# A change to a kernel

A Trainium2 kernel in raw Bass. Each change is traced through the code before it is run; then its result is given, and at the end why.

## The inputs

From the reference program:

~~~python
kernel_name = 'mk_adj_preln_d1_adj_256_2d266e'
_drawn_inputs = setup_inputs
def setup_inputs(seed: int = 0):
    np.random.seed(seed)
    _w = jnp.asarray
    def _rec_inputs():
        import jax
        import jax.numpy as jnp
        _gk = jax.random.key(seed)
        x = -0.0002928 + 1 * jax.random.normal(jax.random.fold_in(_gk, 1), (32, 512, 256), jnp.float32)
        _w = (1.0 + jnp.arange(512, dtype=jnp.float32)) ** -0.5
        _w = _w / _w.mean()
        _pij = jnp.clip(0.0078125 * _w[:, None] * _w[None, :], 0.0, 1.0)
        _a = jax.random.uniform(jax.random.fold_in(_gk, 2), (32, 512, 512)) < _pij
        adj = _a.astype(jnp.int32)
        return x, adj
    x, adj = _rec_inputs()
    def _L0_gnn_setup():
        import jax, jax.numpy as jnp
        import numpy as np
        OUT = 256
        NUM_LAYERS = 3
        def _gru_cell(inp, h, w_ih, w_hh, b_ih, b_hh):
            gi = inp @ w_ih.T + b_ih
            gh = h @ w_hh.T + b_hh
            i_r, i_z, i_n = jnp.split(gi, 3, axis=-1)
            h_r, h_z, h_n = jnp.split(gh, 3, axis=-1)
            r = jax.nn.sigmoid(i_r + h_r)
            z = jax.nn.sigmoid(i_z + h_z)
            n = jnp.tanh(i_n + r * h_n)
            return (1.0 - z) * n + z * h
        key = jax.random.key(seed)
        ks = jax.random.split(key, 8)
        B, N, D = (32, 512, 256)
        x = jax.random.normal(ks[0], (B, N, D), dtype=jnp.float32)
        adj = jax.random.randint(ks[1], (B, N, N), 0, 2, dtype=jnp.int32)
        s = 1.0 / np.sqrt(OUT)
        weight = jax.random.uniform(ks[2], (NUM_LAYERS, OUT, OUT), jnp.float32, -s, s)
        w_ih = jax.random.uniform(ks[3], (3 * OUT, OUT), jnp.float32, -s, s)
        w_hh = jax.random.uniform(ks[4], (3 * OUT, OUT), jnp.float32, -s, s)
        b_ih = jax.random.uniform(ks[5], (3 * OUT,), jnp.float32, -s, s)
        b_hh = jax.random.uniform(ks[6], (3 * OUT,), jnp.float32, -s, s)
        return {'x': x, 'adj': adj, 'weight': weight, 'w_ih': w_ih, 'w_hh': w_hh, 'b_ih': b_ih, 'b_hh': b_hh}
    _L0_gnn_all = _L0_gnn_setup()
    _L0_gnn_in = {k: v for k, v in _L0_gnn_all.items() if k in ('weight', 'w_ih', 'w_hh', 'b_ih', 'b_hh', )}
    del _L0_gnn_all
    return {
        "x": x,
        "adj": adj,
        "L0_gnn_weight": _L0_gnn_in["weight"],
        "L0_gnn_w_ih": _L0_gnn_in["w_ih"],
        "L0_gnn_w_hh": _L0_gnn_in["w_hh"],
        "L0_gnn_b_ih": _L0_gnn_in["b_ih"],
        "L0_gnn_b_hh": _L0_gnn_in["b_hh"],
    }
def setup_inputs(seed=0):
    import zlib
    import numpy as np
    out = dict(_drawn_inputs(seed))
    spreads = {}
    factors = {'L0_gnn_b_hh': 3.304}
    for name, (base, spread) in spreads.items():
        noise = np.random.default_rng([zlib.crc32(name.encode()), seed]).standard_normal(out[name].shape)
        drawn = base * np.exp(spread * noise) if base else spread * noise
        out[name] = jnp.asarray(drawn.astype(out[name].dtype))
    for name, factor in factors.items():
        out[name] = (out[name] * factor).astype(out[name].dtype)
    return out
~~~

## The kernel

This version passes the check below. Parts that the changes do not touch are left out, as marked.

~~~python
from contextlib import ExitStack
import concourse.bass as bass
from concourse import mybir
F32 = mybir.dt.float32
F16 = mybir.dt.float16
I32 = mybir.dt.int32
ALU = mybir.AluOpType
ACT = mybir.ActivationFunctionType
AX = mybir.AxisListType
P = 128
H_SCALE = 2.0 ** 3
AGG_SCALE = 2.0
W_SCALE = 2.0 ** 12
LN_EPS = 1e-5
WARM_UP = 40
POW2_BITS = 0x7F800000
def gnn_kernel(nc, x, adj, w_t, wih_t, whh_t, bih, bhh, out):
    B, N, D = x.shape
    LAYERS = w_t.shape[0]
    GATES = wih_t.shape[1]
    SC = N // P
    DC = D // P
    GC = GATES // P
    HN = N // 2
    FORMS = 4
    BLOCKS = 7
    G = 3
    PAIRS = B // 2
    ITEMS = 2 * LAYERS
    WCOLS = GATES // 2
    WPRODS = LAYERS * DC * 2
    PER_LAYER = DC * 2
    TURNS_PER_PAIR = 2 * LAYERS
    ctx = ExitStack()
    with ctx:
        def sb(name, shape, dt):
            return ctx.enter_context(nc.sbuf_tensor(name, shape, dt))
        def bank(name, shape, dt):
            return ctx.enter_context(nc.psum_tensor(name, shape, dt))
        def sem(name):
            return ctx.enter_context(nc.semaphore(name))
# ... lines 42 to 44 left out
        HALF = DC * HN
# ... lines 46 to 49 left out
        c22_sb = stage[:, spare + 2 * HALF:spare + 3 * HALF].rearrange("p (g t) -> p g t", g=DC)
# ... lines 51 to 53 left out
        wh_hi = sb("wh_hi", [P, BLOCKS, G, P], F16)
        wh_lo = sb("wh_lo", [P, BLOCKS, G, P], F16)
# ... lines 56 to 108 left out
        T1, T3, T2, T4 = range(FORMS)
# ... lines 110 to 114 left out
        a_ps = bank("a_ps", [P, DC, HN], F32)
        b_ps = bank("b_ps", [P, DC, HN], F32)
        p_ps = bank("p_ps", [P, DC, HN], F32)
        an_ps = bank("an_ps", [P, DC, HN], F32)
        bn_ps = bank("bn_ps", [P, DC, HN], F32)
        pn_ps = bank("pn_ps", [P, DC, HN], F32)
# ... lines 121 to 178 left out
        agg_lo_ready = sem("agg_lo_ready")
        ta_ready = [sem(f"ta_ready{k}") for k in range(FORMS)]
        ta_hi_ready = [sem(f"ta_hi_ready{k}") for k in range(FORMS)]
        ta_lo_ready = [sem(f"ta_lo_ready{k}") for k in range(FORMS)]
# ... lines 183 to 190 left out
        m1n_ready = sem("m1n_ready")
        m5_ready = sem("m5_ready")
        m5n_ready = sem("m5n_ready")
# ... lines 194 to 198 left out
        u2n_ready = sem("u2n_ready")
        u4_ready = sem("u4_ready")
        u4n_ready = sem("u4n_ready")
        u3_ready = sem("u3_ready")
        u3n_ready = sem("u3n_ready")
        c22_ready = sem("c22_ready")
        c22n_ready = sem("c22n_ready")
        rz11_ready = sem("rz11_ready")
        rz12_ready = sem("rz12_ready")
# ... lines 208 to 214 left out
        pre_ready = [[sem(f"pre_ready{j}{t}") for t in range(2)] for j in range(2)]
# ... lines 216 to 221 left out
        def graphs(p, m):
            return 2 * p + (m + 1)
        def loads(p):
            return 16 * p + 16
        def halves(p, q, j):
            return DC * ITEMS * p + (DC * q + j + 1)
        def items(p, q):
            return ITEMS * p + (q + 1)
        def cols(t):
            return slice(t * HN, (t + 1) * HN)
        def state(m, l, early):
            return hT[m] if l > 0 or early else h0T[m]
        def quarters(t):
            return t[:, :, :].rearrange("p c (k n) -> p (c k) n", n=HN)
        def raw(t, j, d):
            return t.rearrange("p c (g j i) -> p c g j i", g=G, i=P)[:, d, :, j, :]
        def raw_top(t, d):
            return t.rearrange("p c (g j i) -> p c g j i", g=G, i=P)[:, d, :, 0, :]
        def form_count(l, k):
            return k if l == 0 else FORMS + l
        def before(p, q):
            return (p, q - 1) if q > 0 else (p - 1, ITEMS - 1)
        def following(p, q):
            return (p, q + 1) if q < ITEMS - 1 else (p + 1, 0)
        def fin_turns(p):
            return 16 * 2 * (p + 1)
        def turns(p, l):
            return 16 * (TURNS_PER_PAIR * p + 2 * (l + 1))
        def product(n):
            l, c, g = n // PER_LAYER, n // 2 % DC, n % 2
            return l, c, slice(g * WCOLS, (g + 1) * WCOLS)
        def product_bank(n):
            return prod_ps[n % len(prod_ps)][:, 0:WCOLS]
        block = ctx.enter_context(nc.Block())
        @block.sync
        def _(sp):
            def graph(t, p, m):
                return t[bass.ds(2 * p + m, 1)].rearrange("b (c p) f -> (b p) c f", p=P)
            def load_adj(p, m):
                sp.dma_start(adj_in[m][:, :, :], graph(adj, p, m)).then_inc(adj_loaded[m], 16)
            def load_x(p, m):
                if p > 0:
                    sp.wait_ge(ln_centered, SC * graphs(p - 1, m))
                sp.dma_start(x_in[m][:, :, :], graph(x, p, m)).then_inc(x_loaded[m], 16)
            def store(p, m):
                sp.wait_ge(out_added, 2 * graphs(p, m))
                sp.dma_start(graph(out, p, m), x_out[m][:, :, :]).then_inc(stored[m], 16)
            def turn_h0(p, m, first=False):
                if not first:
                    sp.wait_ge(n12_ready, items(p - 1, ITEMS - 2 + m))
# ... lines 272 to 283 left out
            def turn_fin(p, m):
                for done, fin, tr in ((h_hi_ready, fin_hi[m], hT_hi[m][1]), (h_lo_ready, fin_lo[m], hT_lo[m][1])):
                    sp.wait_ge(done, items(p, ITEMS - 2 + m))
                    sp.dma_start_transpose(fin[:, :, :, :].rearrange("p d c i -> p (d c) i"),
                                           tr[:, :, :].rearrange("p d n -> p (d n)")).then_inc(fin_turned[m], 16)
            def load_xo(p, m, first):
                if not first:
                    sp.wait_ge(stored[m], loads(p - 1))
                sp.dma_start(x_out[m][:, :, :], graph(x, p, m)).then_inc(xo_loaded[m], 16)
            def pair(p, first=False, last=False):
                turn_h0(p, 1, first)
                if first:
# ... lines 296 to 343 left out
        def _(pool):
# ... lines 345 to 352 left out
            def rstd(p, m):
                pool.wait_ge(ln_eps_added, graphs(p, m))
                pool.tensor_tensor(ln_rstd[m][:, :], ln_ve[m][:, :], minus_half[:, :],
                                   ALU.pow).then_inc(ln_rstd_ready, 1)
            def sum_h0(p, m, first=False):
                if not first:
                    pool.wait_ge(h_new, items(p - 1, m))
                pool.wait_ge(turned[m], turns(p, 0))
                pool.tensor_tensor(state(m, 0, first)[:, :, :], hT_hi[m][0][:, :, :], hT_lo[m][0][:, :, :],
                                   ALU.add).then_inc(h0_summed, 1)
            def state_lo(p, q):
                l, m = q // 2, q % 2
                pool.wait_ge(h_hi_ready, items(p, q))
                pool.tensor_tensor(hT_lo[m][(l + 1) % 2][:, :, :], hT[m][:, :, :], hT_hi[m][(l + 1) % 2][:, :, :],
                                   ALU.subtract).then_inc(h_lo_ready, 1)
            def ta_low(p, q, k):
                pool.wait_ge(ta_hi_ready[k], items(p, q))
                pool.tensor_tensor(ta_lo[:, k, :], ta_sb[:, k, :], ta_hi[:, k, :],
                                   ALU.subtract).then_inc(ta_lo_ready[k], 1)
            def th13_low(p, q):
                pool.wait_ge(th13_hi_ready, items(p, q))
                pool.tensor_tensor(th_lo[:, 0:2, :], th_sb[:, 0:2, :], th_hi[:, 0:2, :],
                                   ALU.subtract).then_inc(th13_lo_ready, 1)
            def th24_low(p, q):
                pool.wait_ge(th24_hi_ready, items(p, q))
                pool.tensor_tensor(th_lo[:, 2:4, :], th_sb[:, 2:4, :], th_hi[:, 2:4, :],
                                   ALU.subtract).then_inc(th24_lo_ready, 1)
            def form_low(k):
                pool.wait_ge(form_hi_ready, k + 1)
                pool.tensor_tensor(wx_lo[:, 0, 3 + k, :, :], form_sb[:, k, :, :], wx_hi[:, 0, 3 + k, :, :],
                                   ALU.subtract).then_inc(form_lo_ready, 1)
            def formh_low(k):
                pool.wait_ge(formh_hi_ready, k + 1)
                pool.tensor_tensor(wh_lo[:, 3 + k, :, :], formh_sb[k], wh_hi[:, 3 + k, :, :],
                                   ALU.subtract).then_inc(formh_lo_ready, 1)
            def forms_low(l):
                pool.wait_ge(form_hi_ready, FORMS + l)
                pool.tensor_tensor(wx_lo[:, l, 3:3 + FORMS, :, :], form_sb[:, :, :, :], wx_hi[:, l, 3:3 + FORMS, :, :],
                                   ALU.subtract).then_inc(form_lo_ready, 1)
            def ln_lo(p, m):
                pool.wait_ge(ln_hi_ready, graphs(p, m))
                pool.tensor_tensor(nat_lo[m][:, :, :, :], ln_y[m][:, :, :, :], nat_hi[m][:, :, :, :],
                                   ALU.subtract).then_inc(ln_lo_ready, 1)
            def fin_sum(p, m):
                pool.wait_ge(fin_turned[m], fin_turns(p))
                pool.tensor_tensor(ln_y[m][:, :, :, :], fin_hi[m][:, :, :, :], fin_lo[m][:, :, :, :],
                                   ALU.add).then_inc(fin_summed, 1)
            def first_item():
                th24_low(0, 0)
                ta_low(0, 0, T1)
                ta_low(0, 0, T2)
                formh_low(2)
                form_low(2)
                ta_low(0, 0, T3)
                ln_lo(0, 1)
                formh_low(3)
# ... lines 409 to 412 left out
            def item(p, q, first, last):
                l, m = q // 2, q % 2
                th24_low(p, q)
                ta_low(p, q, T1)
                ta_low(p, q, T2)
                ta_low(p, q, T3)
                if q == 0:
                    sum_h0(p, 1)
                if q == ITEMS - 1 and not last:
                    sum_h0(p + 1, 0)
                state_lo(*before(p, q))
                ta_low(p, q, T4)
                if q < ITEMS - 1 or not last:
                    th13_low(*following(p, q))
                if q < 2 and not first:
                    fin_sum(p - 1, m)
                if l == LAYERS - 1 and not last:
                    ln_lo(p + 1, m)
                if q in (1 if first else 0, 3) and not last:
                    rstd(p + 1, q // 2)
                if first and q % 2 == 1 and l + 1 < LAYERS:
                    forms_low(l + 1)
                if q == ITEMS - 1 and last:
                    fin_sum(p, 0)
            def pair(p, first=False, last=False):
                for q in range(1 if first else 0, ITEMS):
                    item(p, q, first, last)
# ... lines 440 to 455 left out
        def _(act):
            def ln_center(p, m):
                act.wait_ge(ln_nb_ready, graphs(p, m))
                for c in range(SC):
                    act.activation(ln_y[m][:, :, c, :], x_in[m][:, c, :].rearrange("p (d i) -> p d i", i=P), ACT.Relu,
                                   bias=ln_nb[m][:, c:c + 1], scale=ln_rs[m][:, c:c + 1]).then_inc(ln_centered, 1)
            def ln_hi(p, m):
                act.wait_ge(ln_centered, SC * graphs(p, m))
                act.activation(nat_hi[m][:, :, :, :], ln_y[m][:, :, :, :], ACT.Copy).then_inc(ln_hi_ready, 1)
            def state_hi(p, q, first):
                l, m = q // 2, q % 2
                act.wait_ge(h_new, items(p, q))
                if l == 0 and not first:
                    act.wait_ge(fin_turned[m], fin_turns(p - 1))
                act.activation(hT_hi[m][(l + 1) % 2][:, :, :], hT[m][:, :, :], ACT.Copy).then_inc(h_hi_ready, 1)
            def ta_high(p, q, k):
                act.wait_ge(ta_ready[k], items(p, q))
                act.activation(ta_hi[:, k, :], ta_sb[:, k, :], ACT.Copy).then_inc(ta_hi_ready[k], 1)
            def th13_high(p, q):
                act.wait_ge(th13_ready, items(p, q))
                act.activation(th_hi[:, 0:2, :], th_sb[:, 0:2, :], ACT.Copy).then_inc(th13_hi_ready, 1)
            def th24_high(p, q):
                act.wait_ge(th4_ready, items(p, q))
                act.activation(th_hi[:, 2:4, :], th_sb[:, 2:4, :], ACT.Copy).then_inc(th24_hi_ready, 1)
            def r_gate(src, j, t):
                act.activation(r_sb[:, j, cols(t)], src[:, 0, :], ACT.Sigmoid, bias=bsum[:, j:j + 1],
                               scale=gate_unscale[:, 0:1]).then_inc(r_sig[j][t], 1)
            def z_gate(src, j, t):
                act.activation(z_sb[:, j, cols(t)], src[:, 1, :], ACT.Sigmoid, bias=bsum[:, DC + j:DC + j + 1],
                               scale=gate_unscale[:, 0:1]).then_inc(z_sig[j][t], 1)
            def tanh(j, part=slice(0, N)):
                act.activation(n_sb[:, j, part], pre_sb[:, j, part], ACT.Tanh,
                               bias=bih_sb[:, 2 * DC + j:2 * DC + j + 1],
                               scale=gate_unscale[:, 0:1]).then_inc(n_tanh, 1)
            def agg_high_first(p, q):
                act.wait_ge(agg_ready, halves(p, q, 0))
                act.activation(c12_sb[:, :], agg_ps[:, 0, HN:N], ACT.Copy,
                               scale=AGG_SCALE / H_SCALE).then_inc(c12_ready, 1)
                act.activation(agg_hi[:, 0, 0:HN], agg_ps[:, 0, 0:HN], ACT.Copy,
                               scale=AGG_SCALE / H_SCALE).then_inc(agg_hi_ready, 1)
            def agg_high_second(p, q):
                act.wait_ge(agg_ready, halves(p, q, 1))
                act.activation(agg_hi[:, 1, :], agg_ps[:, 1, :], ACT.Copy,
                               scale=AGG_SCALE / H_SCALE).then_inc(agg_hi_ready, 1)
            def copy_m1(p, q):
                act.wait_ge(m1_ready, items(p, q))
                act.activation(b_ps[:, :, :], a_ps[:, :, :], ACT.Copy).then_inc(m1_copied, 1)
            def copy_m1n(p, q):
                act.wait_ge(m1n_ready, items(p, q))
                act.activation(bn_ps[:, :, :], an_ps[:, :, :], ACT.Copy).then_inc(m1n_copied, 1)
            def copy_m5(p, q):
                act.wait_ge(m5_ready, items(p, q))
                act.activation(m5_sb, p_ps[:, :, :], ACT.Copy).then_inc(m5_copied, 1)
            def copy_m5n(p, q):
                act.wait_ge(m5n_ready, items(p, q))
                act.activation(m5n_sb, pn_ps[:, :, :], ACT.Copy).then_inc(m5n_copied, 1)
            def gates_second(p, q, last):
                act.wait_ge(c22_ready, items(p, q))
                r_gate(c22_sb, 1, 1)
                act.wait_ge(rz12_ready, items(p, q))
                z_gate(p_ps, 0, 1)
                r_gate(p_ps, 0, 1)
                if not last:
                    act.wait_ge(u3_ready, items(p, q))
                    act.wait_ge(u3n_ready, items(p, q))
                    th13_high(*following(p, q))
                z_gate(c22_sb, 1, 1)
                z_gate(a_ps, 0, 0)
                act.wait_ge(pre_ready[0][0], items(p, q))
                act.wait_ge(pre_ready[0][1], items(p, q))
                tanh(0)
            def first_item():
                agg_high_first(0, 0)
                th24_high(0, 0)
                ta_high(0, 0, T1)
                agg_high_second(0, 0)
                ta_high(0, 0, T2)
                act.wait_ge(b_covered, 2)
                copy_m1(0, 0)
                copy_m1n(0, 0)
                ln_center(0, 1)
                formh_high(2)
                form_high(2)
                copy_m5(0, 0)
                copy_m5n(0, 0)
                ta_high(0, 0, T3)
                ln_hi(0, 1)
                formh_high(3)
                form_high(3)
                ta_high(0, 0, T4)
                rawh_high_last()
                raw_high_last(0)
                act.wait_ge(rz11_ready, 1)
                r_gate(a_ps, 0, 0)
                gates_second(0, 0, False)
                act.activation(prod_sb[:, 1, :, :], prod_sb[:, 1, :, :], ACT.Copy,
                               scale=wx_scale[:, 0:1]).then_inc(wx_scaled, 1)
                act.wait_ge(wx_scaled, 2)
                raw_high_top(1)
                raw_high_last(1)
            def item(p, q, first, last):
                l, m = q // 2, q % 2
                ended = before(p, q)
                act.wait_ge(rz21_ready, items(*ended))
                r_gate(b_ps, 1, 0)
                agg_high_first(p, q)
                act.wait_ge(n21_ready, items(*ended))
                th24_high(p, q)
                ta_high(p, q, T1)
                agg_high_second(p, q)
                act.wait_ge(pre_ready[1][0], items(*ended))
                act.wait_ge(pre_ready[1][1], items(*ended))
                tanh(1)
                ta_high(p, q, T2)
                z_gate(b_ps, 1, 0)
                act.wait_ge(z_sig[1][0], items(*ended))
                copy_m1(p, q)
                copy_m1n(p, q)
                copy_m5(p, q)
                ta_high(p, q, T4)
                copy_m5n(p, q)
                ta_high(p, q, T3)
                if l == LAYERS - 1 and not last:
                    ln_hi(p + 1, m)
                state_hi(*ended, first)
                act.wait_ge(rz11_ready, items(p, q))
                r_gate(a_ps, 0, 0)
                if q in (3, 4) and not last:
                    ln_center(p + 1, q - 3)
                if first and q == 2:
                    raw_high_top(2)
                    raw_high_last(2)
                gates_second(p, q, last and q == ITEMS - 1)
                if first and q % 2 == 1 and l + 1 < LAYERS:
                    act.wait_ge(form_ready, FORMS * (l + 2))
                    act.activation(wx_hi[:, l + 1, 3:3 + FORMS, :, :], form_sb[:, :, :, :],
                                   ACT.Copy).then_inc(form_hi_ready, 1)
            def last_gates(p, q):
                act.wait_ge(pre_ready[1][1], items(p, q))
                tanh(1, cols(1))
                act.wait_ge(rz21_ready, items(p, q))
                r_gate(b_ps, 1, 0)
                z_gate(b_ps, 1, 0)
                act.wait_ge(pre_ready[1][0], items(p, q))
                tanh(1, cols(0))
            def pair(p, first=False, last=False):
                for q in range(1 if first else 0, ITEMS):
                    item(p, q, first, last)
            def raw_high_top(l):
                for d in range(DC):
                    act.activation(wx_hi[:, l, d, :, :], raw_top(prod_sb[:, l, :, :], d),
                                   ACT.Copy).then_inc(raw_hi_ready, 1)
            def raw_high_last(l):
                act.activation(wx_hi[:, l, 2, :, :], raw(prod_sb[:, l, :, :], 1, 1),
                               ACT.Copy).then_inc(raw_hi_ready, 1)
            def rawh_high_top():
                for d in range(DC):
                    act.activation(wh_hi[:, d, :, :], raw_top(whh_sb[:, :, :], d),
                                   ACT.Copy).then_inc(rawh_hi_ready, 1)
            def rawh_high_last():
                act.activation(wh_hi[:, 2, :, :], raw(whh_sb[:, :, :], 1, 1), ACT.Copy).then_inc(rawh_hi_ready, 1)
            def form_high(k):
                act.wait_ge(form_ready, k + 1)
                act.activation(wx_hi[:, 0, 3 + k, :, :], form_sb[:, k, :, :], ACT.Copy).then_inc(form_hi_ready, 1)
            def formh_high(k):
                act.wait_ge(formh_ready, k + 1)
                act.activation(wh_hi[:, 3 + k, :, :], formh_sb[k], ACT.Copy).then_inc(formh_hi_ready, 1)
            def copy_product(n):
                l, c, part = product(n)
# ... lines 625 to 632 left out
            ln_center(0, 0)
            ln_hi(0, 0)
            for n in range(5, 8):
                copy_product(n)
# ... lines 637 to 650 left out
            form_high(1)
            th13_high(0, 0)
            act.wait_ge(biases_ready, 2)
            first_item()
# ... lines 655 to 660 left out
        def _(dve):
            def ln_statistics(m):
                for c in range(SC):
                    dve.bn_stats(ln_st[m][:, c, :], x_in[m][:, c, :]).then_inc(ln_stats, 1)
            def ln_mean_var(m):
                for c in range(SC):
                    dve.bn_aggr(ln_mv[m][:, c, :], ln_st[m][:, c, :]).then_inc(ln_aggr, 1)
            def ln_eps(m):
                dve.tensor_scalar(ln_ve[m][:, :], ln_mv[m][:, :, 1], LN_EPS, None, ALU.add).then_inc(ln_eps_added, 1)
            def ln_scale(m):
                dve.tensor_scalar(ln_rs[m][:, :], ln_rstd[m][:, :], H_SCALE, None, ALU.mult).then_inc(ln_rs_ready, 1)
# ... lines 672 to 677 left out
            def make_mask(m):
                dve.tensor_scalar(mask[m][:, :, :], adj_in[m][:, :, :], 0.0, None,
                                  ALU.not_equal).then_inc(mask_ready, 1)
            def add_out(p, m):
                dve.wait_ge(xo_loaded[m], loads(p))
                dve.wait_ge(fin_summed, graphs(p, m))
                add_half(m, 0)
                add_half(m, 1)
            def add_half(m, d):
                part = x_out[m][:, :, d * P:(d + 1) * P]
                dve.scalar_tensor_tensor(out=part, in0=ln_y[m][:, d, :, :], scalar=1.0 / H_SCALE, in1=part,
                                         op0=ALU.mult, op1=ALU.add).then_inc(out_added, 1)
# ... lines 690 to 705 left out
            def th2_sum(p, q, early):
                dve.wait_ge(th13_ready, items(p, q))
                dve.tensor_tensor(th_sb[:, T2, :], quarters(state(q % 2, q // 2, early))[:, 3, :], th_sb[:, T1, :],
                                  ALU.subtract).then_inc(th2_ready, 1)
            def th4_sum(p, q, early):
                dve.wait_ge(th2_ready, items(p, q))
                dve.tensor_tensor(th_sb[:, T4, :], quarters(state(q % 2, q // 2, early))[:, 2, :], th_sb[:, T2, :],
                                  ALU.subtract).then_inc(th4_ready, 1)
            def ta_sum(p, q, k, src, scale, other, op):
                dve.scalar_tensor_tensor(out=ta_sb[:, k, :], in0=src, scalar=scale * AGG_SCALE / H_SCALE, in1=other,
                                         op0=ALU.mult, op1=op).then_inc(ta_ready[k], 1)
            def ta1_sum(p, q):
                dve.wait_ge(c12_ready, items(p, q))
                dve.wait_ge(agg_hi_ready, halves(p, q, 0))
                ta_sum(p, q, T1, agg_ps[:, 0, 0:HN], -1.0, c12_sb[:, :], ALU.add)
            def ta2_sum(p, q):
                dve.wait_ge(agg_hi_ready, halves(p, q, 1))
                dve.wait_ge(ta_ready[T1], items(p, q))
                ta_sum(p, q, T2, agg_ps[:, 1, HN:N], 1.0, ta_sb[:, T1, :], ALU.subtract)
            def ta3_sum(p, q):
                ta_sum(p, q, T3, agg_ps[:, 1, HN:N], 1.0, c12_sb[:, :], ALU.subtract)
            def ta4_sum(p, q):
                dve.wait_ge(ta_ready[T2], items(p, q))
                ta_sum(p, q, T4, agg_ps[:, 1, 0:HN], 1.0, ta_sb[:, T2, :], ALU.subtract)
            def low_agg(p, q, j):
                part = slice(0, HN) if j == 0 else slice(0, N)
                dve.scalar_tensor_tensor(out=agg_lo[:, j, part], in0=agg_ps[:, j, part], scalar=AGG_SCALE / H_SCALE,
                                         in1=agg_hi[:, j, part], op0=ALU.mult,
                                         op1=ALU.subtract).then_inc(agg_lo_ready, 1)
            def gate_n(p, q, j, t, src):
                dve.wait_ge(r_sig[j][t], items(p, q))
                dve.scalar_tensor_tensor(out=pre_sb[:, j, cols(t)], in0=src[:, 0, :], scalar=bhn[:, j:j + 1],
                                         in1=r_sb[:, j, cols(t)], op0=ALU.add, op1=ALU.mult).then_inc(gated[j][t], 1)
            def pre_n(p, q, j, t, src):
                dve.wait_ge(gated[j][t], items(p, q))
                dve.tensor_tensor(pre_sb[:, j, cols(t)], src[:, 1, :], pre_sb[:, j, cols(t)],
                                  ALU.add).then_inc(pre_ready[j][t], 1)
            def weigh(p, q, early):
                l, m = q // 2, q % 2
                dve.wait_ge(n_tanh, halves(p, q, DC - 1))
                dve.scalar_tensor_tensor(out=dif_sb[:, :, :], in0=n_sb[:, :, :], scalar=H_SCALE,
                                         in1=state(m, l, early)[:, :, :],
                                         op0=ALU.mult, op1=ALU.subtract).then_inc(dif_ready, 1)
                dve.wait_ge(z_sig[0][1], items(p, q))
                dve.wait_ge(z_sig[1][1], items(p, q))
                dve.wait_ge(z_sig[0][0], items(p, q))
                dve.wait_ge(z_sig[1][0], items(p, q))
                dve.wait_ge(dif_ready, items(p, q))
                dve.tensor_tensor(dif_sb[:, :, :], z_sb[:, :, :], dif_sb[:, :, :], ALU.mult).then_inc(zdif_ready, 1)
            def renew(p, q, early):
                l, m = q // 2, q % 2
                dve.wait_ge(zdif_ready, items(p, q))
                if l > 0:
                    dve.wait_ge(h_lo_ready, items(p, q - 2))
                elif not early:
                    dve.wait_ge(h_lo_ready, items(p - 1, ITEMS - 2 + m))
                dve.scalar_tensor_tensor(out=hT[m][:, :, :], in0=n_sb[:, :, :], scalar=H_SCALE, in1=dif_sb[:, :, :],
                                         op0=ALU.mult, op1=ALU.subtract).then_inc(h_new, 1)
            def last_update(n, t):
                p, q = PAIRS - 1, ITEMS - 1
                dve.wait_ge(n_tanh, halves(p, q, DC - 1) + n)
                dve.scalar_tensor_tensor(out=dif_sb[:, :, cols(t)], in0=n_sb[:, :, cols(t)], scalar=H_SCALE,
                                         in1=hT[1][:, :, cols(t)], op0=ALU.mult, op1=ALU.subtract).then_inc(dif_ready, 1)
# ... lines 769 to 776 left out
            def shared_sum(p, q):
                dve.wait_ge(u2_ready, items(p, q))
                dve.wait_ge(m5_copied, items(p, q))
                dve.tensor_tensor(p_ps[:, :, :], b_ps[:, :, :], m5_sb, ALU.add).then_inc(u4_ready, 1)
            def shared_sum_n(p, q):
                dve.wait_ge(u2n_ready, items(p, q))
                dve.wait_ge(m5n_copied, items(p, q))
                dve.tensor_tensor(pn_ps[:, :, :], bn_ps[:, :, :], m5n_sb, ALU.add).then_inc(u4n_ready, 1)
            def corner_sum(p, q):
                dve.wait_ge(u3_ready, items(p, q))
                dve.tensor_tensor(c22_sb, b_ps[:, :, :], m5_sb, ALU.add).then_inc(c22_ready, 1)
            def corner_sum_n(p, q):
                dve.wait_ge(u3n_ready, items(p, q))
                dve.tensor_tensor(c22n_sb[:, :, :], bn_ps[:, :, :], m5n_sb, ALU.add).then_inc(c22n_ready, 1)
            def first_item():
                raw_low_top(0)
# ... lines 793 to 795 left out
                low_agg(0, 0, 1)
                ta3_sum(0, 0)
                ta4_sum(0, 0)
                for k in (2, 3):
# ... lines 800 to 804 left out
                shared_sum_n(0, 0)
                dve.wait_ge(adj_loaded[1], 16)
                make_mask(1)
                rawh_low_last()
                raw_low_last(0)
                corner_sum(0, 0)
                corner_sum_n(0, 0)
                dve.wait_ge(formh_lo_ready, FORMS)
                dve.wait_ge(n11_ready, 1)
                gate_n(0, 0, 0, 0, an_ps)
                pre_n(0, 0, 0, 0, an_ps)
                dve.wait_ge(c22n_ready, 1)
                gate_n(0, 0, 1, 1, c22n_sb)
                pre_n(0, 0, 1, 1, c22n_sb)
                dve.wait_ge(n12_ready, 1)
                gate_n(0, 0, 0, 1, pn_ps)
                pre_n(0, 0, 0, 1, pn_ps)
                th13_sum(0, 1, True)
                dve.wait_ge(th24_lo_ready, 1)
                th2_sum(0, 1, True)
                th4_sum(0, 1, True)
            def item(p, q, first, last):
                l, m = q // 2, q % 2
                ended, coming = before(p, q), following(p, q)
                early = first and q < ITEMS - 1
                ahead = q in (1 if first else 0, 3) and not last
                offset = q in (2 if first else 1, 4) and not last
                g = q // 2
                dve.wait_ge(ta_lo_ready[T1], items(*ended))
                ta1_sum(p, q)
                dve.wait_ge(n21_ready, items(*ended))
                gate_n(*ended, 1, 0, bn_ps)
                pre_n(*ended, 1, 0, bn_ps)
                low_agg(p, q, 0)
                dve.wait_ge(ta_lo_ready[T2], items(*ended))
                ta2_sum(p, q)
                low_agg(p, q, 1)
                dve.wait_ge(ta_lo_ready[T4], items(*ended))
                ta4_sum(p, q)
                dve.wait_ge(ta_lo_ready[T3], items(*ended))
                ta3_sum(p, q)
                weigh(*ended, first)
                renew(*ended, first)
                shared_sum(p, q)
                if q < ITEMS - 1 or not last:
                    dve.wait_ge(th13_lo_ready, items(p, q))
                    th13_sum(*coming, early)
                shared_sum_n(p, q)
                dve.wait_ge(n11_ready, items(p, q))
                gate_n(p, q, 0, 0, an_ps)
                pre_n(p, q, 0, 0, an_ps)
                if offset:
                    ln_offset(p + 1, (q - 1) // 3 if not first else (q - 2) // 2)
                corner_sum(p, q)
                corner_sum_n(p, q)
                if q < ITEMS - 1 or not last:
                    dve.wait_ge(th24_lo_ready, items(p, q))
                    th2_sum(*coming, early)
                dve.wait_ge(c22n_ready, items(p, q))
                gate_n(p, q, 1, 1, c22n_sb)
                if q < ITEMS - 1 or not last:
                    th4_sum(*coming, early)
                if q in (1, 2) and not first:
                    dve.wait_ge(xo_loaded[q - 1], loads(p - 1))
                    dve.wait_ge(fin_summed, graphs(p - 1, q - 1))
                    add_half(q - 1, 0)
                pre_n(p, q, 1, 1, c22n_sb)
                if ahead:
                    dve.wait_ge(x_loaded[g], loads(p + 1))
                    ln_statistics(g)
                    dve.wait_ge(ln_stats, SC * graphs(p + 1, g))
                dve.wait_ge(n12_ready, items(p, q))
                gate_n(p, q, 0, 1, pn_ps)
                pre_n(p, q, 0, 1, pn_ps)
                if ahead:
                    ln_mean_var(g)
                    dve.wait_ge(ln_aggr, SC * graphs(p + 1, g))
                    ln_eps(g)
                if l == LAYERS - 1 and not last:
                    dve.wait_ge(adj_loaded[m], loads(p + 1))
                    make_mask(m)
                if q in (1, 2) and not first:
                    add_half(q - 1, 1)
                if first and q % 2 == 1 and l + 1 < LAYERS:
                    raw_low_top(l + 1)
                    raw_low_last(l + 1)
                    dve.wait_ge(form_lo_ready, form_count(l, FORMS))
                    for k in range(FORMS):
                        make_form(l + 1, k)
            def pair(p, first=False, last=False):
                for q in range(1 if first else 0, ITEMS):
                    item(p, q, first, last)
            def raw_low_top(l):
                for d in range(DC):
                    dve.wait_ge(raw_hi_ready, 3 * l + d + 1)
                    dve.tensor_tensor(wx_lo[:, l, d, :, :], raw_top(prod_sb[:, l, :, :], d), wx_hi[:, l, d, :, :],
                                      ALU.subtract).then_inc(raw_lo_ready, 1)
            def raw_low_last(l):
                dve.wait_ge(raw_hi_ready, 3 * l + 3)
                dve.tensor_tensor(wx_lo[:, l, 2, :, :], raw(prod_sb[:, l, :, :], 1, 1), wx_hi[:, l, 2, :, :],
                                  ALU.subtract).then_inc(raw_lo_ready, 1)
            def rawh_low_top():
                for d in range(DC):
                    dve.wait_ge(rawh_hi_ready, d + 1)
                    dve.tensor_tensor(wh_lo[:, d, :, :], raw_top(whh_sb[:, :, :], d), wh_hi[:, d, :, :],
                                      ALU.subtract).then_inc(rawh_lo_ready, 1)
            def rawh_low_last():
                dve.wait_ge(rawh_hi_ready, 3)
                dve.tensor_tensor(wh_lo[:, 2, :, :], raw(whh_sb[:, :, :], 1, 1), wh_hi[:, 2, :, :],
                                  ALU.subtract).then_inc(rawh_lo_ready, 1)
            def weight_sum(w, out, made, k):
                a, b, op = ((raw(w, 1, 0), raw(w, 1, 1), ALU.add), (out[0], raw(w, 0, 0), ALU.subtract),
                            (raw(w, 0, 0), raw(w, 1, 0), ALU.subtract), (raw(w, 0, 1), out[1], ALU.subtract))[k]
                return dve.tensor_tensor(out[k], a, b, op).then_inc(made, 1)
            def make_formh(k):
                if k in (1, 3):
                    dve.wait_ge(formh_ready, k)
                weight_sum(whh_sb[:, :, :], formh_sb, formh_ready, k)
            def make_form(l, k):
                if k in (1, 3):
                    dve.wait_ge(form_ready, FORMS * l + k)
                weight_sum(prod_sb[:, l, :, :], [form_sb[:, i, :, :] for i in range(FORMS)], form_ready, k)
            def first_mean(m):
                dve.wait_ge(ln_stats, SC * (m + 1))
                ln_mean_var(m)
                dve.wait_ge(ln_aggr, SC * (m + 1))
                ln_eps(m)
            def first_statistics(m):
                dve.wait_ge(x_loaded[m], 16)
                ln_statistics(m)
# ... lines 935 to 940 left out
            dve.wait_ge(w0_loaded, 16)
            dve.wait_ge(w_loaded, 16 * (LAYERS - 1))
            dve.tensor_reduce(wmax[:, 0:1], w_sb[:, :, :, :].rearrange("p a b c -> p (a b c)"), AX.X, ALU.max,
                              apply_absolute_value=True).then_inc(wmax_ready, 1)
# ... lines 945 to 1008 left out
            dve.wait_ge(n21_ready, items(PAIRS - 1, ITEMS - 1))
            gate_n(PAIRS - 1, ITEMS - 1, 1, 0, bn_ps)
            pre_n(PAIRS - 1, ITEMS - 1, 1, 0, bn_ps)
            last_update(1, 0)
            add_turned(PAIRS - 1, 1)
        @block.tensor
        def _(pe):
            def turn_out(m):
                for n, i in enumerate((1, 0)):
# ... lines 1018 to 1023 left out
                    last.then_inc(out_turned, 1)
            def weigh_block(dst, slots, gates, w_hi, w_lo, x_hi, x_lo, start=False):
                for s, g in zip(slots, gates):
                    pe.matmul(dst[:, s, :], w_hi[:, g, :], x_hi, start=start and s == slots[0], stop=False,
                              skip_group_check=True)
                    pe.matmul(dst[:, s, :], w_hi[:, g, :], x_lo, start=False, stop=False, skip_group_check=True)
                    last = pe.matmul(dst[:, s, :], w_lo[:, g, :], x_hi, start=False, stop=True, skip_group_check=True)
                return last
            def cover(dst):
                for c in range(SC):
                    at = dst[:, :, :].rearrange("p c t -> p (c t)")[:, c * P:(c + 1) * P]
                    mm = pe.matmul(at, ident_h[:, :], ident_h[:, :], start=c == 0, stop=True, skip_group_check=True)
                mm.then_inc(b_covered, 1)
            def item(p, q, first, last):
                l, m = q // 2, q % 2
                start = first and q == 0
                fresh = first and q % 2 == 0
                ended = before(p, q)
                t0, t1 = cols(0), cols(1)
                hh, hl = hT_hi[m][l % 2], hT_lo[m][l % 2]
                def rz(dst, w_hi, w_lo, k, x_hi, x_lo, begin=False):
                    return weigh_block(dst, (0, 1), (0, 1), w_hi[:, k, :, :], w_lo[:, k, :, :], x_hi, x_lo, begin)
                def cand_h(dst, k, x_hi, x_lo, begin=False):
                    return weigh_block(dst, (0,), (2,), wh_hi[:, k, :, :], wh_lo[:, k, :, :], x_hi, x_lo, begin)
                def cand_a(dst, k, x_hi, x_lo):
                    return weigh_block(dst, (1,), (2,), wxh[:, k, :, :], wxl[:, k, :, :], x_hi, x_lo)
                wxh, wxl = wx_hi[:, l, :, :, :], wx_lo[:, l, :, :, :]
                h11, h21, h22 = ((hh[:, d, t], hl[:, d, t]) for d, t in ((0, t0), (1, t0), (1, t1)))
                a11, a21, a22 = ((agg_hi[:, d, t], agg_lo[:, d, t]) for d, t in ((0, t0), (1, t0), (1, t1)))
                th = [(th_hi[:, k, :], th_lo[:, k, :]) for k in range(FORMS)]
                ta = [(ta_hi[:, k, :], ta_lo[:, k, :]) for k in range(FORMS)]
                A11, A12, A22, S1, S2, S3, S4 = range(BLOCKS)
                if l == 0:
                    pe.wait_ge(mask_ready, graphs(p, m))
# ... lines 1058 to 1061 left out
                for j in range(DC):
                    for c in range(SC):
                        pe.matmul(agg_ps[:, j, :], nat_hi[m][:, j, c, :], mask[m][:, c, :],
                                  start=c == 0, stop=False)
                        mm = pe.matmul(agg_ps[:, j, :], nat_lo[m][:, j, c, :], mask[m][:, c, :],
                                       start=False, stop=c == SC - 1)
                    mm.then_inc(agg_ready, 1)
                if l == 0:
                    pe.wait_ge(turned[m], turns(p, 0))
                if start:
                    pe.wait_ge(prod_copied, WPRODS)
                    cover(b_ps)
                    cover(bn_ps)
                    pe.wait_ge(rawh_lo_ready, 2)
                    rz(a_ps, wh_hi, wh_lo, A11, *h11, begin=True)
                    cand_h(an_ps, A11, *h11, begin=True)
                    pe.wait_ge(agg_lo_ready, 1)
                    pe.wait_ge(raw_lo_ready, 2)
                    rz(a_ps, wxh, wxl, A11, *a11).then_inc(m1_ready, 1)
                    cand_a(an_ps, A11, *a11).then_inc(m1n_ready, 1)
                    pe.wait_ge(th13_lo_ready, 1)
                    pe.wait_ge(formh_lo_ready, 1)
                    rz(p_ps, wh_hi, wh_lo, S1, *th[T1], begin=True)
                    cand_h(pn_ps, S1, *th[T1], begin=True)
                    pe.wait_ge(ta_lo_ready[T1], 1)
                    pe.wait_ge(form_lo_ready, 1)
                    rz(p_ps, wxh, wxl, S1, *ta[T1]).then_inc(m5_ready, 1)
                    cand_a(pn_ps, S1, *ta[T1]).then_inc(m5n_ready, 1)
                    pe.wait_ge(m1_copied, 1)
                    rz(a_ps, wh_hi, wh_lo, A12, *h21)
                    pe.wait_ge(th24_lo_ready, 1)
                    pe.wait_ge(formh_lo_ready, 2)
                else:
                    pe.wait_ge(r_sig[0][0], items(*ended))
                    pe.wait_ge(z_sig[0][0], items(*ended))
                    rz(a_ps, wh_hi, wh_lo, A11, *h11, begin=True)
                    pe.wait_ge(r_sig[0][1], items(*ended))
                    pe.wait_ge(z_sig[0][1], items(*ended))
                    pe.wait_ge(th13_lo_ready, items(p, q))
                    rz(p_ps, wh_hi, wh_lo, S1, *th[T1], begin=True)
                    pe.wait_ge(pre_ready[0][0], items(*ended))
                    cand_h(an_ps, A11, *h11, begin=True)
                    pe.wait_ge(agg_lo_ready, halves(p, q, 0))
                    if fresh:
                        pe.wait_ge(raw_lo_ready, 3 * l + 2)
                    rz(a_ps, wxh, wxl, A11, *a11).then_inc(m1_ready, 1)
                    pe.wait_ge(pre_ready[0][1], items(*ended))
                    cand_h(pn_ps, S1, *th[T1], begin=True)
                    pe.wait_ge(ta_lo_ready[T1], items(p, q))
                    if fresh:
                        pe.wait_ge(form_lo_ready, form_count(l, 1))
                    rz(p_ps, wxh, wxl, S1, *ta[T1]).then_inc(m5_ready, 1)
                    cand_a(an_ps, A11, *a11).then_inc(m1n_ready, 1)
                    pe.wait_ge(m1_copied, items(p, q))
                    rz(a_ps, wh_hi, wh_lo, A12, *h21)
                    cand_a(pn_ps, S1, *ta[T1]).then_inc(m5n_ready, 1)
                    pe.wait_ge(th24_lo_ready, items(p, q))
                rz(b_ps, wh_hi, wh_lo, S2, *th[T2])
                pe.wait_ge(m1n_copied, items(p, q))
                pe.wait_ge(ta_lo_ready[T2], items(p, q))
                if fresh:
                    pe.wait_ge(form_lo_ready, form_count(l, 2))
                cand_a(bn_ps, S2, *ta[T2])
                rz(b_ps, wxh, wxl, S2, *ta[T2]).then_inc(u2_ready, 1)
                cand_h(bn_ps, S2, *th[T2]).then_inc(u2n_ready, 1)
                cand_h(an_ps, A12, *h21)
                pe.wait_ge(agg_lo_ready, halves(p, q, 1))
                cand_a(an_ps, A12, *a21).then_inc(n11_ready, 1)
                rz(a_ps, wxh, wxl, A12, *a21).then_inc(rz11_ready, 1)
                pe.wait_ge(u4_ready, items(p, q))
                pe.wait_ge(ta_lo_ready[T3], items(p, q))
                if start:
                    pe.wait_ge(formh_lo_ready, 3)
                if fresh:
                    pe.wait_ge(form_lo_ready, form_count(l, 3))
                rz(b_ps, wh_hi, wh_lo, S3, *th[T3])
                rz(b_ps, wxh, wxl, S3, *ta[T3]).then_inc(u3_ready, 1)
                pe.wait_ge(u4n_ready, items(p, q))
                cand_h(bn_ps, S3, *th[T3])
                cand_a(bn_ps, S3, *ta[T3]).then_inc(u3n_ready, 1)
                if start:
                    pe.wait_ge(formh_lo_ready, 4)
                if fresh:
                    pe.wait_ge(form_lo_ready, form_count(l, 4))
                rz(p_ps, wh_hi, wh_lo, S4, *h22)
                rz(p_ps, wxh, wxl, S4, *a22).then_inc(rz12_ready, 1)
                cand_h(pn_ps, S4, *h22)
                cand_a(pn_ps, S4, *a22).then_inc(n12_ready, 1)
                pe.wait_ge(c22_ready, items(p, q))
                pe.wait_ge(ta_lo_ready[T4], items(p, q))
                if start:
                    pe.wait_ge(rawh_lo_ready, 3)
                if fresh:
                    pe.wait_ge(raw_lo_ready, 3 * l + 3)
                rz(b_ps, wh_hi, wh_lo, A22, *th[T4])
                rz(b_ps, wxh, wxl, A22, *ta[T4]).then_inc(rz21_ready, 1)
                pe.wait_ge(c22n_ready, items(p, q))
                cand_h(bn_ps, A22, *th[T4])
                cand_a(bn_ps, A22, *ta[T4]).then_inc(n21_ready, 1)
            def pair(p, first=False, last=False):
                for q in range(ITEMS):
                    item(p, q, first, last)
            pe.wait_ge(consts_ready, 2)
            for _ in range(WARM_UP):
                pe.matmul(an_ps[:, 0, 0:P], ident_h[:, :], ident_h[:, :], start=True, stop=True)
            pe.wait_ge(w0_loaded, 16)
            for n in range(WPRODS):
# ... lines 1169 to 1171 left out
                if n == PER_LAYER:
                    pe.wait_ge(w_loaded, 16 * (LAYERS - 1))
                if n >= len(prod_ps):
                    pe.wait_ge(prod_copied, n + 1 - len(prod_ps))
                for e in range(DC):
                    mm = pe.matmul(product_bank(n), w_sb[:, l, e, c * P:(c + 1) * P], wih_sb[:, e, part],
                                   start=e == 0, stop=e == DC - 1)
                mm.then_inc(prod_ready, 1)
                if n == 5:
                    pe.wait_ge(wmax_ready, 3)
# ... lines 1182 to 1190 left out
def kernel(x, adj, L0_gnn_weight, L0_gnn_w_ih, L0_gnn_w_hh, L0_gnn_b_ih, L0_gnn_b_hh):
# ... lines 1192 to 1202 left out
    }
    nc = bacc.Bacc("TRN2", target_bir_lowering=False, num_devices=1)
    args = [nc.dram_tensor(k, a.shape, mybir.dt.from_np(a.dtype), kind="ExternalInput").ap()
            for k, a in arrays.items()]
    args.append(nc.dram_tensor("out", x.shape, F32, kind="ExternalOutput").ap())
# ... lines 1208 to 1211 left out
~~~

## The check

Each version is built for the chip and then run in the instruction-level simulator with its race detector on. The run must end, and the outputs must be finite and agree with the reference within bounds. A version can fail by a data race, a semaphore race, a deadlock, NaN or inf, wrong values, a read of memory that it has not written, or a refusal by the build. The simulator fills memory that was never written with NaN and refuses most reads of bytes that still belong to an earlier tile.

## Change 1, to the kernel above

~~~diff
--- before.py
+++ after.py
@@ -509,18 +509,21 @@
             def copy_m5n(p, q):
                 act.wait_ge(m5n_ready, items(p, q))
                 act.activation(m5n_sb, pn_ps[:, :, :], ACT.Copy).then_inc(m5n_copied, 1)
-            def gates_second(p, q, last):
+            def gates_second(p, q, last, start=False):
                 act.wait_ge(c22_ready, items(p, q))
                 r_gate(c22_sb, 1, 1)
-                act.wait_ge(rz12_ready, items(p, q))
-                z_gate(p_ps, 0, 1)
-                r_gate(p_ps, 0, 1)
-                if not last:
+                z_gate(c22_sb, 1, 1)
+                if not last and not start:
                     act.wait_ge(u3_ready, items(p, q))
                     act.wait_ge(u3n_ready, items(p, q))
                     th13_high(*following(p, q))
-                z_gate(c22_sb, 1, 1)
-                z_gate(a_ps, 0, 0)
+                act.wait_ge(rz12_ready, items(p, q))
+                r_gate(p_ps, 0, 1)
+                z_gate(p_ps, 0, 1)
+                if start:
+                    act.wait_ge(u3_ready, items(p, q))
+                    act.wait_ge(u3n_ready, items(p, q))
+                    th13_high(*following(p, q))
                 act.wait_ge(pre_ready[0][0], items(p, q))
                 act.wait_ge(pre_ready[0][1], items(p, q))
                 tanh(0)
@@ -547,7 +550,8 @@
                 raw_high_last(0)
                 act.wait_ge(rz11_ready, 1)
                 r_gate(a_ps, 0, 0)
-                gates_second(0, 0, False)
+                z_gate(a_ps, 0, 0)
+                gates_second(0, 0, False, True)
                 act.activation(prod_sb[:, 1, :, :], prod_sb[:, 1, :, :], ACT.Copy,
                                scale=wx_scale[:, 0:1]).then_inc(wx_scaled, 1)
                 act.wait_ge(wx_scaled, 2)
@@ -566,20 +570,21 @@
                 act.wait_ge(pre_ready[1][0], items(*ended))
                 act.wait_ge(pre_ready[1][1], items(*ended))
                 tanh(1)
-                ta_high(p, q, T2)
                 z_gate(b_ps, 1, 0)
                 act.wait_ge(z_sig[1][0], items(*ended))
                 copy_m1(p, q)
+                ta_high(p, q, T2)
+                copy_m5(p, q)
                 copy_m1n(p, q)
-                copy_m5(p, q)
+                copy_m5n(p, q)
                 ta_high(p, q, T4)
-                copy_m5n(p, q)
                 ta_high(p, q, T3)
-                if l == LAYERS - 1 and not last:
-                    ln_hi(p + 1, m)
                 state_hi(*ended, first)
                 act.wait_ge(rz11_ready, items(p, q))
                 r_gate(a_ps, 0, 0)
+                z_gate(a_ps, 0, 0)
+                if l == LAYERS - 1 and not last:
+                    ln_hi(p + 1, m)
                 if q in (3, 4) and not last:
                     ln_center(p + 1, q - 3)
                 if first and q == 2:
@@ -838,11 +843,11 @@
                 low_agg(p, q, 0)
                 dve.wait_ge(ta_lo_ready[T2], items(*ended))
                 ta2_sum(p, q)
+                dve.wait_ge(ta_lo_ready[T3], items(*ended))
+                ta3_sum(p, q)
                 low_agg(p, q, 1)
                 dve.wait_ge(ta_lo_ready[T4], items(*ended))
                 ta4_sum(p, q)
-                dve.wait_ge(ta_lo_ready[T3], items(*ended))
-                ta3_sum(p, q)
                 weigh(*ended, first)
                 renew(*ended, first)
                 shared_sum(p, q)
@@ -1099,35 +1104,38 @@
                     pe.wait_ge(z_sig[0][1], items(*ended))
                     pe.wait_ge(th13_lo_ready, items(p, q))
                     rz(p_ps, wh_hi, wh_lo, S1, *th[T1], begin=True)
-                    pe.wait_ge(pre_ready[0][0], items(*ended))
-                    cand_h(an_ps, A11, *h11, begin=True)
                     pe.wait_ge(agg_lo_ready, halves(p, q, 0))
                     if fresh:
                         pe.wait_ge(raw_lo_ready, 3 * l + 2)
                     rz(a_ps, wxh, wxl, A11, *a11).then_inc(m1_ready, 1)
+                    pe.wait_ge(pre_ready[0][0], items(*ended))
+                    cand_h(an_ps, A11, *h11, begin=True)
                     pe.wait_ge(pre_ready[0][1], items(*ended))
                     cand_h(pn_ps, S1, *th[T1], begin=True)
+                    cand_a(an_ps, A11, *a11).then_inc(m1n_ready, 1)
                     pe.wait_ge(ta_lo_ready[T1], items(p, q))
                     if fresh:
                         pe.wait_ge(form_lo_ready, form_count(l, 1))
                     rz(p_ps, wxh, wxl, S1, *ta[T1]).then_inc(m5_ready, 1)
-                    cand_a(an_ps, A11, *a11).then_inc(m1n_ready, 1)
+                    cand_a(pn_ps, S1, *ta[T1]).then_inc(m5n_ready, 1)
                     pe.wait_ge(m1_copied, items(p, q))
-                    rz(a_ps, wh_hi, wh_lo, A12, *h21)
-                    cand_a(pn_ps, S1, *ta[T1]).then_inc(m5n_ready, 1)
                     pe.wait_ge(th24_lo_ready, items(p, q))
                 rz(b_ps, wh_hi, wh_lo, S2, *th[T2])
+                pe.wait_ge(agg_lo_ready, halves(p, q, 1))
+                mm = rz(a_ps, wxh, wxl, A12, *a21)
+                if start:
+                    mm.then_inc(rz11_ready, 1)
                 pe.wait_ge(m1n_copied, items(p, q))
+                cand_h(bn_ps, S2, *th[T2])
                 pe.wait_ge(ta_lo_ready[T2], items(p, q))
                 if fresh:
                     pe.wait_ge(form_lo_ready, form_count(l, 2))
-                cand_a(bn_ps, S2, *ta[T2])
                 rz(b_ps, wxh, wxl, S2, *ta[T2]).then_inc(u2_ready, 1)
-                cand_h(bn_ps, S2, *th[T2]).then_inc(u2n_ready, 1)
+                if not start:
+                    rz(a_ps, wh_hi, wh_lo, A12, *h21).then_inc(rz11_ready, 1)
+                cand_a(bn_ps, S2, *ta[T2]).then_inc(u2n_ready, 1)
                 cand_h(an_ps, A12, *h21)
-                pe.wait_ge(agg_lo_ready, halves(p, q, 1))
                 cand_a(an_ps, A12, *a21).then_inc(n11_ready, 1)
-                rz(a_ps, wxh, wxl, A12, *a21).then_inc(rz11_ready, 1)
                 pe.wait_ge(u4_ready, items(p, q))
                 pe.wait_ge(ta_lo_ready[T3], items(p, q))
                 if start:
~~~

### Trace

1. The diff, hunk by hunk.
 - ACT `gates_second`: gains `start`. `z_gate(c22_sb, 1, 1)` and, outside the start, `th13_high` move ahead of the `rz12_ready` wait. The two `p_ps` gates swap. `z_gate(a_ps, 0, 0)` leaves.
 - ACT `first_item`: `z_gate(a_ps, 0, 0)` follows `r_gate(a_ps, 0, 0)`.
 - ACT `item`: `ta_high` T2 goes after `copy_m1`; the copies are reordered; `z_gate(a_ps, 0, 0)` goes after `r_gate`; `ln_hi` goes after both.
 - DVE `item`: `ta3_sum` with its wait goes before `low_agg(p, q, 1)`.
 - PE `item`: candidate products move among an_ps, pn_ps and bn_ps. The A12 products into a_ps are reordered, and `rz11_ready` is signalled by the input half at the start and by the state half elsewhere.

2. Semaphore counts. Does each item still add 1 to `rz11_ready`? At item 0, `if start: mm.then_inc(rz11_ready, 1)`, with the state half already issued in the start branch. At later items only `rz(a_ps, wh_hi, wh_lo, A12, *h21).then_inc(rz11_ready, 1)`. Values run 1, 2, ..., 96 for 16 pairs of 6. `z_sig[0][0]` gets one increment per item, all from ACT. `u2n_ready` is now on `cand_a`, the last bn_ps block before the signal.

3. Can `z_gate(a_ps, 0, 0)` overwrite z_sb while DVE still reads it? `weigh(*ended)` reads all of `z_sb`. Formerly `c22_ready` of the current item stood before this gate. In the new `item`, `state_hi(*ended, first)` comes first on ACT and has `act.wait_ge(h_new, items(p, q))` for the ended item. `renew` increments `h_new` after `dve.wait_ge(zdif_ready, ...)`, and zdif is the instruction that read z_sb. For q=1 of pair 0 this waits for 1, for pair 1 q=0 it waits for 6. The write is ordered, and the same wait covers the earlier `z_gate(c22_sb, 1, 1)`.

4. The start has no ended item, so could z_sb share bytes with a setup buffer? Its allocation is in left-out lines. At that point `rz11_ready` ≥ 1 implies `formh_lo_ready` ≥ 2, and `c22_ready` adds 3 through `u3_ready`. The fourth form is no longer implied by `rz12_ready` before `z_gate(c22_sb, 1, 1)`. The printed wait for all four, `dve.wait_ge(formh_lo_ready, FORMS)`, precedes the writes of `pre_sb`, not of z_sb. Nothing printed puts setup data in z_sb; this remains unseen rather than proved.

5. a_ps. Copy `copy_m1` reads it after `m1_ready`; PE waits `m1_copied` before both A12 halves. ACT gates read it after rz11, which outside the start is on the last A12 product. In-order matmul completion makes that single signal cover the earlier input half: the Trainium skill on TensorE states that matmuls start and complete in program order. The next `begin=True` waits for `r_sig[0][0]` and `z_sig[0][0]`. At the start the state half was issued after `m1_copied` and before the signalled input half, so both are in.

6. an_ps and pn_ps. `cand_h(an_ps, A11, ..., begin=True)` still follows `pre_ready[0][0]` of the ended item, and `cand_h(pn_ps, ...)` follows `pre_ready[0][1]`. Does an early `cand_a` lose to a later clear? Each `begin` in its bank precedes the bank's `cand_a`; slot 1 is first written after slot 0's clear, so it overwrites. `copy_m1n` reads an_ps, and A12 comes after `m1n_copied`. `shared_sum_n` writes pn_ps after `m5n_copied`; PE's S4 comes after `u4n_ready`, which is waited earlier. No bank is shared by two engines at once here.

7. b_ps and bn_ps. PE writes b_ps after `m1_copied` and bn_ps after `m1n_copied`, still above `cand_h(bn_ps, S2, ...)`. `ta_lo_ready[T2]` stands before both uses of `ta[T2]`; `th24_lo_ready` before both uses of `th[T2]`. At the start the form count 2 is waited in the branch. ACT's `copy_m1n` into bn_ps follows `pre_ready[1][0]` and `[1][1]` of the ended item, so DVE's reads of bn_ps are finished. They never use `start=True` after `cover`, and the bits stay set.

8. `ta3_sum` moved. It reads `agg_ps[:, 1, HN:N]`; `agg_hi_ready` at `halves(p, q, 1)` was waited in `ta2_sum`, which is just above. `c12_sb` was waited in `ta1_sum`. Could the next aggregation overwrite agg_ps while `ta4_sum`, now the last reader, runs? PE waits `ta_lo_ready[T4]` and `[T3]` and `agg_lo_ready` of the same item before its end; the two `ta_lo_ready` follow `ta_ready` through ACT and Pool, and `agg_lo_ready` comes from DVE's `low_agg`. Whatever lines 1058 to 1061 wait for, these reads are finished.

9. ACT's reordered copies, for a cycle. ACT reaches `copy_m1` after `tanh(1)` and the b_ps gate, needing only `m1_ready`; that needs `agg_lo_ready` half 0, from DVE after `n21_ready` and `r_sig[1][0]` of the ended item, both past. T2 needs `ta2_sum`, which depends on ended values and `agg_high_second`. `copy_m5`, `copy_m1n`, `copy_m5n` need `ta_lo_ready[T1]` and `pre_ready` of the ended item. None needs a later ACT instruction. PE's T2 wait comes after ACT's T2, with Pool's T2 after T1. T4 before T3 on ACT, and T3 before T4 on Pool, only makes Pool wait for ACT.

10. `th13_high` before `rz12_ready`, for a cycle. In later items DVE's `th13_sum(*coming)` comes after `shared_sum`, before any gate of the current item. `u3n_ready` needs `u4n_ready`, which follows it on DVE; neither needs `r_sig[0][1]`. It overwrites `th_hi[:, 0:2]` after `u3_ready` and `u3n_ready`, past the last T1 and T3 reads. In the start, DVE's `th13_sum(0, 1, True)` follows `gate_n(0, 0, 0, 1, pn_ps)`, needing `r_sig[0][1]`; there ACT issues `r_gate(p_ps, 0, 1)` before `th13_high`. The split by `start` removes the cycle that would have been possible.

11. PE waits moved earlier: `agg_lo_ready` half 1 now precedes `m1n_copied`. DVE's `low_agg(p, q, 1)` needs nothing from this item beyond `agg_high_second`, T1 and T2 sums and old `ta_lo_ready` values. At the start, ACT issues `agg_high_second` before its copies. Lines 793 to 795 are unseen, but `low_agg(0, 0, 1)` is printed before the forms and sums that need PE's later results.

12. `ln_hi` moved. At q=4 it handles graph 0, centred at q=3; at q=5 graph 1, centred at q=4 after `ln_hi`. Pool's `ln_lo` comes after `th13_low`, near the item's end, and `sum_h0(p + 1, 0)` at q=5 needs graph 0's parts from q=4. No circular wait appears. `nat_hi[m]` is overwritten after this item's `agg_ready`.

13. Last item: `last` skips `th13_high`; `z_gate(a_ps, 0, 0)` was already issued in `item`, so `last_update` still has all its z signals. State h21 is read before `n12_ready`, which guards its replacement for layer 0.

14. Weighing: no fault follows from the printed lines. The riskiest access is the early z_sb write, closed by the `h_new` wait in `state_hi`; the start's unseen z_sb allocation is the residue. The expectation is that the run ends with matching values.

Verdict before the run: it passes the check (chance of passing: 87 in 100).

### Result

The version passed the check. It also gave the right result on a Trainium2 chip.

## Why change 1 passed

A near version deadlocked:

~~~text
DeadlockException: Deadlock detected!
simulate(): machine quiescent with 23 timeline(s) still parked — deadlock:
  core 0 I-1337: parked on SemWait { wait: SyncWait { sync_type: semaphore, id: 174, ant_name: Some("th13_ready"), wait_mode: sem_ge_imm, wait_value: Some(2), wait_reg: None }, receive_overhead_ns: 8 }
  core 0 I-2437: parked on SemWait { wait: SyncWait { sync_type: semaphore, id: 204, ant_name: Some("r_sig01"), wait_mode: sem_ge_imm, wait_value: Some(1), wait_reg: None }, receive_overhead_ns: 7 }
[cut]
~~~

From that version to this one:

~~~diff
--- before.py
+++ after.py
@@ -510,9 +510,9 @@
                 act.wait_ge(m5n_ready, items(p, q))
                 act.activation(m5n_sb, pn_ps[:, :, :], ACT.Copy).then_inc(m5n_copied, 1)
-            def gates_second(p, q, last):
+            def gates_second(p, q, last, start=False):
                 act.wait_ge(c22_ready, items(p, q))
                 r_gate(c22_sb, 1, 1)
                 z_gate(c22_sb, 1, 1)
-                if not last:
+                if not last and not start:
                     act.wait_ge(u3_ready, items(p, q))
                     act.wait_ge(u3n_ready, items(p, q))
@@ -521,4 +521,8 @@
                 r_gate(p_ps, 0, 1)
                 z_gate(p_ps, 0, 1)
+                if start:
+                    act.wait_ge(u3_ready, items(p, q))
+                    act.wait_ge(u3n_ready, items(p, q))
+                    th13_high(*following(p, q))
                 act.wait_ge(pre_ready[0][0], items(p, q))
                 act.wait_ge(pre_ready[0][1], items(p, q))
@@ -548,5 +552,5 @@
                 r_gate(a_ps, 0, 0)
                 z_gate(a_ps, 0, 0)
-                gates_second(0, 0, False)
+                gates_second(0, 0, False, True)
                 act.activation(prod_sb[:, 1, :, :], prod_sb[:, 1, :, :], ACT.Copy,
                                scale=wx_scale[:, 0:1]).then_inc(wx_scaled, 1)
~~~

The easiest break is in item 0. Change 1 moves `th13_high(*following(p, q))` on ACT ahead of the `p_ps` gates in later items only, and keeps it behind them in item 0. There it waits for `th13_ready` at `items(0, 1)`, which is 2. In DVE's `first_item`, `th13_sum(0, 1, True)` stands after `gate_n(0, 0, 0, 1, pn_ps)`, which waits for `r_sig[0][1]` at 1. Only `r_gate(p_ps, 0, 1)` on ACT raises that.

The near version had `if not last:` with the early `th13_high` for item 0 too, ahead of `r_gate(p_ps, 0, 1)`. ACT then waits for DVE's sum, and DVE for ACT's gate. The message fits: I-1337 is parked on `th13_ready` at 2 and I-2437 on `r_sig01` at 1. These are likely the ACT and DVE ends; the message names no engine.

Here `if not last and not start:` skips the early call, and `if start:` issues it after the gate. Later items can keep it early because DVE's `th13_sum(*coming, early)` stands ahead of every gate of the current item.

After item 0, the early z_sb writes are held by `state_hi(*ended, first)`, whose wait on `h_new` follows DVE's last z_sb read. The deciding rule, that two in-order queues must not each wait for a later instruction of the other, comes from the code and the message.

The trace in hindsight. The forecast was right. Step 10 decided it: it found that `first_item` orders `gate_n` before `th13_sum`, unlike later items, and that the split by `start` removes the cycle. The near version's run confirms that cycle.



Step 4 left the allocation of z_sb open; the pass shows no conflict in the simulator. Step 11 rested partly on unseen lines before `low_agg(0, 0, 1)`; the pass settles that for this run. Its list also omits `ta3_sum`, now ahead of `low_agg(p, q, 1)` on DVE; that sum adds only a wait for an old `ta_lo_ready` value, so the conclusion stands. Step 8 needed no unseen line, since PE's printed waits on `ta_lo_ready` and `agg_lo_ready` come before the next aggregation. Step 13's claim about z signals for `last_update` also leans on left-out lines.

To carry over. When a wait moves earlier in a helper shared by a special first item and the steady loop, trace its producer's queue order separately in each, and check that nothing ahead of the producer needs an instruction behind the moved wait.
